# A change to a kernel

A Trainium2 kernel in raw Bass. Each change is traced through the code before it is run; then its result is given, and at the end why.

## The inputs

The reference program's inputs, by name, type and shape:

~~~text
L0_attn_x: float32 [4, 1024, 128]
L0_attn_Wq: float32 [1024, 128]
L0_attn_Wk: float32 [256, 128]
L0_attn_Wv: float32 [256, 128]
L0_attn_Wo: float32 [128, 1024]
L0_ffn_Wg: float32 [128, 8]
L0_ffn_W1: float32 [8, 128, 512]
L0_ffn_b1: float32 [8, 512]
L0_ffn_W2: float32 [8, 512, 128]
L0_ffn_b2: float32 [8, 128]
L0_c: float32 [4, 128]
L0_wmod: float32 [128, 768]
~~~

## The kernel

This version passes the check below. Parts that the changes do not touch are left out, as marked.

~~~python
from contextlib import ExitStack
import numpy as np
import concourse.bass as bass
from concourse import mybir
F32 = mybir.dt.float32
F32R = mybir.dt.float32r
BF16 = mybir.dt.bfloat16
I32 = mybir.dt.int32
U32 = mybir.dt.uint32
ALU = mybir.AluOpType
ACT = mybir.ActivationFunctionType
P = 128
BATCHES = 4
SEQ = 1024
HEADS, KV, D = 16, 4, 64
REP = HEADS // KV
SOFTCAP = 30.0
SCORE_SCALE = 1.0 / (D ** 0.5 * SOFTCAP)
EPS = 1e-5
EXPERTS, FF = 8, 512
FC = FF // P
TOKENS = BATCHES * SEQ
TILES = TOKENS // P
BATCH_TILES = SEQ // P
BLOCKS = TILES // 2
BT = 2 * P
CAP = TOKENS // EXPERTS
ST = CAP // P
HALF = P // 2
B = 32
HALVES = (slice(0, HALF), slice(HALF, P))
ROW_H, ROW_G, ROW_X, ROW_ID, ROW = 0, P, 2 * P, 3 * P, 400
# ... lines 33 to 41 stand in the diff
    ("k",): 4,
    ("logits", 0): 4, ("logits", 1): 2,
# ... lines 44 to 46 left out
    ("v",): 1,
    ("wo",): 1,
# ... lines 49 to 56 stand in the diff
    return t - (t + BATCH_TILES - 1) // BATCH_TILES
def mixes(t):
# ... lines 59 to 61 left out
def build(nc, x, wq, wk, wv, wo, wg, w1, b1, w2, b2, c, wmod, out):
# ... lines 63 to 65 left out
    with ctx:
# ... lines 67 to 72 left out
        def sems(*names):
            return [sem(n) for n in names]
        x_sb = sb("x_sb", [P, TILES, P])
        Q = sb("Q", [P, Q_RING, 2 * REP, BT])
        K = sb("K", [P, K_RING, 2, BT])
        V = sb("V", [P, V_RING, KV * D])
        VD = sb("VD", [P, VD_RING, KV * D])
        VM = sb("VM", [P, VM_RING, KV * D])
        PR = sb("PR", [P, P_RING, 2 * REP * P])
        PM = sb("PM", [P, P_RING, 2 * REP * P])
        O = sb("O", [P, 2, 2, REP * P])
        OH = sb("OH", [P, 2, 2, REP * P], F32R)
        OL = sb("OL", [P, 2, 2, REP * P], F32R)
# ... lines 86 to 88 left out
        R = sb("R", [P, REP * P])
# ... lines 90 to 95 left out
        WoH, WoL = sb("WoH", [P, 2 * REP, P], F32R), sb("WoL", [P, 2 * REP, P], F32R)
# ... lines 97 to 106 left out
        mod = sb("mod", [P, BATCHES, 3, P])
# ... lines 108 to 110 left out
        XN = sb("XN", [P, BT])
        XH, XL = sb("XH", [P, 2, BT], F32R), sb("XL", [P, 2, BT], F32R)
        stats1, mv1 = sb("stats1", [P, 2, 6]), sb("mv1", [P, TILES, 2])
        stats2, mv2 = sb("stats2", [P, 6]), sb("mv2", [P, TILES, 2])
        var1, rstd1, minus1, shift1 = sb("var1", [P, TILES]), sb("rstd1", [P, TILES]), sb("minus1", [P, TILES]), sb("shift1", [P, TILES])
        var2, rstd2 = sb("var2", [P, TILES]), sb("rstd2", [P, TILES])
        PAY = sb("PAY", [P, PAY_RING, ROW])
        h2T = sb("h2T", [P, P])
        logits, e8 = sb("logits", [P, TILES, 8]), sb("e8", [P, 8])
# ... lines 120 to 127 left out
        ident = sb("ident", [P, P])
        before = sb("before", [P, P])
        earlier = YT[:, 0:P]
# ... lines 131 to 133 left out
        neg_half = sb("neg_half", [P, 2])
# ... lines 135 to 137 left out
        rows = []
# ... lines 139 to 144 left out
        w2_sb = [at.rearrange("p (c n) -> p c n", n=P) for at in w2_at]
        w1_sb = w_stage[:, :].rearrange("p (e f) -> p e f", e=EXPERTS)
        hidden = [PM[:, 2 * n:2 * n + 2, :].rearrange("p a (b s) -> p (a b) s", s=CAP) for n in range(2)]
        xTH, xTL = xT[:, 0, :, :], xT[:, 1, :, :]
        w1H, w1L = (w[:, :].rearrange("p (n f) -> p n f", n=2) for w in (WqH, WqL))
        b2_row = V[:, 0:4, :].rearrange("p a (b n) -> p (a b) n", n=P)
        done_rows = [at[:, :].rearrange("p (s d) -> p s d", s=ST) for at in (sumsT, R)]
        own = pb("own", [P, 2, REP * P])
        turns = pb("turns", [P, 6, 512])
# ... lines 154 to 156 left out
        mod_out, empty_in, row_rest_in = sems("mod_out", "empty_in", "row_rest_in")
        pay_out = [sem(f"pay_out{n}") for n in range(PAY_RING)]
        x1_out = [sem(f"x1_out{n}") for n in range(PAY_RING)]
        rows_in = [sem(f"rows_in{n}") for n in range(EXPERTS)]
        w2_in = [sem(f"w2_in{n}") for n in range(EXPERTS)]
        mixed_in = [sem(f"mixed_in{n}") for n in range(VM_RING)]
        final_out = [sem(f"final_out{n}") for n in range(2)]
        consts, banks_cleared, c_exped, c_plus, c_inverted, silu_done, columns_done, rows_done, mod_kept, sa_kept, ca_kept = sems(
            "consts", "banks_cleared", "c_exped", "c_plus", "c_inverted", "silu_done", "columns_done", "rows_done", "mod_kept", "sa_kept", "ca_kept")
        cb_kept, sign_done, size_done, gate_half, gates_kept, weights_h, weights_l = sems(
            "cb_kept", "sign_done", "size_done", "gate_half", "gates_kept", "weights_h", "weights_l")
        ga_signed, ga_kept, ga_sized, ga_half, ga_done = sems("ga_signed", "ga_kept", "ga_sized", "ga_half", "ga_done")
        stats1_done, mv1_done, var1_done, rstd1_done, minus1_done, shift1_done, normed1, x_turned, xh_done, xf_done, xl_done = sems(
            "stats1_done", "mv1_done", "var1_done", "rstd1_done", "minus1_done", "shift1_done", "normed1", "x_turned", "xh_done", "xf_done", "xl_done")
        k_projected, k_kept, v_projected, v_kept, vd_done = sems("k_projected", "k_kept", "v_projected", "v_kept", "vd_done")
        q_projected = [sem(f"q_projected{g}") for g in range(KV)]
        q_kept = [sem(f"q_kept{n}") for n in range(KV)]
        scored, merged, tanhed, exped, masked, pv_done, summed = sems(
            "scored", "merged", "tanhed", "exped", "masked", "pv_done", "summed")
        sums_turned, inverted, spread_done, scaled, oh_done, ol_done = sems(
            "sums_turned", "inverted", "spread_done", "scaled", "oh_done", "ol_done")
        wo_done, yT_kept, y_turned, x1_done, stats2_done, mv2_done, var2_done, rstd2_done = sems(
            "wo_done", "yT_kept", "y_turned", "x1_done", "stats2_done", "mv2_done", "var2_done", "rstd2_done")
        n_done, m_done, h2_done, h2_turned, h2_kept, logits_done, l_kept, top_done, at_done, neg_done = sems(
            "n_done", "m_done", "h2_done", "h2_turned", "h2_kept", "logits_done", "l_kept", "top_done", "at_done", "neg_done")
        one_done, seen_done, e_done, gate_done, g_done, placed, slot_done, slot_i_done, id_done = sems(
            "one_done", "seen_done", "e_done", "gate_done", "g_done", "placed", "slot_done", "slot_i_done", "id_done")
# ... lines 184 to 189 stand in the diff
        stage_m = w_stage[:, (HEADS + 2 * KV) * D:(HEADS + 2 * KV) * D + 6 * P]
        stage_o = w_stage[:, EXPERTS * FF - HEADS * D:EXPERTS * FF].rearrange("p (i n) -> p i n", n=P)
        QH = HEADS * D // 2
        split = (
            (WkH[:, :], WkL[:, :], stage_k), (WqH[:, :QH], WqL[:, :QH], stage_q[:, :QH]), (WvH[:, :], WvL[:, :], stage_v),
            (WqH[:, QH:], WqL[:, QH:], stage_q[:, QH:]),
            (WoH[:, REP:, :], WoL[:, REP:, :], stage_o[:, REP:, :]), (WoH[:, :REP, :], WoL[:, :REP, :], stage_o[:, :REP, :]))
        SPLIT_K, SPLIT_Q0, SPLIT_V, SPLIT_Q1, SPLIT_O1, SPLIT_O0 = range(6)
        split_in = (wk_in, wq_in, wv_in, wq_in, wo_in, wo_in)
        CONSTS = 14
        turn_banks = [turns[:, n, :] for n in (0, 1)]
        up_banks = [own[:, 0, :], own[:, 1, :], turns[:, 2, :], turns[:, 3, :]]
        down_banks = [turns[:, n, :] for n in (4, 5)]
        bank = {}
        def program_sp(sp):
            x_v = x.rearrange("(b t p) d -> b p t d", t=BATCH_TILES, p=P)
            sorted_v = sorted_rows.rearrange("(e n p) r -> e p n r", e=EXPERTS, p=P)[:, :, 0:ST, :]
            sp.dma_start(x_sb[:, 0:BATCH_TILES, :], x_v[0]).then_inc(x_in[0], 16)
# ... lines 208 to 218 left out
            for e in range(EXPERTS):
                sp.dma_start(sorted_v[e], empty_row.unsqueeze(1).to_broadcast([P, ST, ROW])).then_inc(empty_in, 16)
# ... lines 221 to 224 left out
            sp.dma_start(mod[:, :, :, :].rearrange("p b j n -> p (b j n)"),
                         mod_dram.rearrange("b n -> (b n)").unsqueeze(0).to_broadcast([P, BATCHES * 3 * P])).then_inc(mod_in, 16)
# ... lines 227 to 238 left out
            def store_x(t):
                r = t % PAY_RING
                sp.wait_ge(x1_done, t + 1)
                sp.dma_start(out[t * P:(t + 1) * P, :], PAY[:, r, ROW_X:ROW_X + P]).then_inc(x1_out[r], 16)
            for e in range(-24, TILES - 14, 2):
# ... lines 244 to 251 left out
            sp.wait_ge(pv_done, TILES)
            sp.dma_start(b2_row, b2.unsqueeze(0).to_broadcast([P, EXPERTS, P])).then_inc(b2_in, 16)
            sp.wait_ge(empty_in, 16 * EXPERTS)
            sp.wait_ge(scored, 2 * TILES)
            for r in range(PAY_RING):
                sp.wait_ge(pay_out[r], 16 * (TILES // PAY_RING))
            for e in range(EXPERTS):
                if e == 0:
                    sp.dma_start(rows[e][:, :, 0:P], sorted_v[e][:, :, 0:P]).then_inc(rows_in[e], 16)
                    sp.dma_start(rows[e][:, :, P:ROW], sorted_v[e][:, :, P:ROW]).then_inc(row_rest_in, 16)
                    sp.wait_ge(oh_done, 2 * TILES)
                    sp.wait_ge(ol_done, 2 * TILES)
                    sp.wait_ge(summed, TILES)
                else:
                    sp.dma_start(rows[e], sorted_v[e]).then_inc(rows_in[e], 16)
                sp.dma_start(w2_sb[e], w2[e].rearrange("(c p) n -> p c n", p=P)).then_inc(w2_in[e], 16)
            for n in range(2):
                sp.wait_ge(final_out[n], 16 * ST * EXPERTS // 2)
# ... lines 270 to 276 stand in the diff
                return n, bank[use]
            def take_two(*use):
                n = HOME[use[0], use[1] % 2, *use[2:]]
# ... lines 280 to 282 left out
                bank[use] = turns[:, n:n + 2, :]
                return n, bank[use]
            def three_passes(dst, wh, wl, xh, xl):
                pe.matmul(dst, wh, xh, start=True, stop=False)
                pe.matmul(dst, wh, xl, start=False, stop=False)
                return pe.matmul(dst, wl, xh, start=False, stop=True)
            def turn_x(k):
                n, ps = take("x", k)
                pe.wait_ge(normed1, 2 * k + 2)
                for j in range(2):
                    last = pe.transpose(ps[:, j * P:(j + 1) * P], XN[:, j * P:(j + 1) * P], ident[:, :])
                last.then_inc(x_turned, 1)
                freed[n] = xl_done, k + 1
            def project_k(k):
                n, ps = take("k", k)
# ... lines 298 to 300 left out
                for c_ in range(2):
                    w = slice(c_ * P, (c_ + 1) * P)
                    last = three_passes(ps[:, c_ * BT:(c_ + 1) * BT], WkH[:, w], WkL[:, w], XH[:, k % 2, :], XL[:, k % 2, :])
                last.then_inc(k_projected, 1)
                freed[n] = k_kept, k + 1
            def project_v(k):
                n, ps = take("v", k)
# ... lines 308 to 310 left out
                for j in range(2):
                    tok, dst = slice(j * P, (j + 1) * P), ps[:, j * BT:(j + 1) * BT]
                    pe.matmul(dst, XH[:, k % 2, tok], WvH[:, :], start=True, stop=False)
                    pe.matmul(dst, XL[:, k % 2, tok], WvH[:, :], start=False, stop=False)
                    last = pe.matmul(dst, XH[:, k % 2, tok], WvL[:, :], start=False, stop=True)
                last.then_inc(v_projected, 1)
                freed[n] = v_kept, k + 1
            def project_q(k, g):
                n, ps = take("q", k, g)
# ... lines 320 to 322 left out
                for a in range(2):
                    w = slice((2 * g + a) * P, (2 * g + a + 1) * P)
                    last = three_passes(ps[:, a * BT:(a + 1) * BT], WqH[:, w], WqL[:, w], XH[:, k % 2, :], XL[:, k % 2, :])
                last.then_inc(q_projected[g], 1)
                freed[n] = q_kept[g], k + 1
            def score(t, h):
# ... lines 329 to 340 left out
                if first(t):
                    for half in range(2):
                        for a in range(2):
                            last = pe.matmul(own[HALVES[half], a, :].rearrange("p (r n) -> p r n", n=P),
# ... lines 345 to 347 left out
                n, ps = take_two("before", t, h)
# ... lines 349 to 352 left out
                for lo in range(P - B, -1, -B):
                    for a in range(2):
                        last = pe.matmul(ps[lo:lo + B, a, :].rearrange("p (r n) -> p r n", n=P)[:, :, 0:lo + B],
# ... lines 356 to 359 left out
            def attend(t):
                n, ps = take_two("pv", t)
# ... lines 362 to 373 left out
                for x in range(2):
                    for c in range(2):
                        v = V[:, t % V_RING, :] if first(t) else VM[:, t % VM_RING, :] if c else V[:, (t - 1) % V_RING, :]
                        for g in range(KV):
                            d = slice(g * D + 32 * x, g * D + 32 * x + 32)
                            last = pe.matmul(out_of(c, x, g), v[:, d], probabilities(PM if first(t) else PR, slice(0, P), g, c),
                                             start=(x == 0), stop=(x == 1 and first(t)), tile_position=(0, 32 * g))
                if not first(t):
                    for x in range(2):
                        for g in range(KV):
                            d = slice(g * D + 32 * x, g * D + 32 * x + 32)
                            for c in range(2):
                                last = pe.matmul(out_of(c, x, g), VD[HALVES[c], t % VD_RING, d], probabilities(PM, HALVES[c], g, c),
                                                 start=False, stop=(x == 1), tile_position=(HALF * c, 32 * g))
                last.then_inc(pv_done, 1)
                freed[n] = scaled, 2 * t + 1
                freed[n + 1] = scaled, 2 * t + 2
            def sums(t):
                n, ps = take("sums", t)
# ... lines 393 to 396 left out
                for g in range(KV):
                    p = (PM if first(t) else PR)[:, (2 * t + g // 2) % P_RING, :]
                    last = pe.matmul(ps[32 * g:32 * g + 32, :], ones32[:, :], p[:, (g % 2) * REP * P:(g % 2 + 1) * REP * P],
                                     start=True, stop=True, tile_position=(0, 32 * g))
                last.then_inc(summed, 1)
                freed[n] = sums_turned, t + 1
            def out_project(k):
# ... lines 404 to 416 stand in the diff
                n, ps = take("y", t)
                pe.wait_ge(yT_kept, t // 2 + 1)
                pe.transpose(ps[:, 0:P], YT[:, t % 2 * P:(t % 2 + 1) * P], ident[:, :]).then_inc(y_turned, 1)
                freed[n] = h2_done, t + 1
            def turn_h2(t):
                n, ps = take("h2", t)
                pe.wait_ge(h2_done, t + 1)
                pe.transpose(ps[:, 0:P], PAY[:, t % PAY_RING, ROW_H:ROW_H + P], ident[:, :]).then_inc(h2_turned, 1)
                freed[n] = h2_kept, t + 1
            def score_experts(t):
                n, ps = take("logits", t)
                pe.wait_ge(h2_kept, t + 1)
                pe.matmul(ps[:, 0:EXPERTS], h2T[:, :], Wg[:, :], start=True, stop=True).then_inc(logits_done, 1)
                freed[n] = l_kept, t + 1
            def count(t):
                n, ps = take("count", t)
                pe.wait_ge(one_done, t + 1)
                if t:
                    pe.wait_ge(seen_done, t)
                pe.matmul(ps[:, 0:EXPERTS], earlier_b[:, :], onehot[:, t, :], start=True, stop=False)
                pe.matmul(ps[:, 0:EXPERTS], ones_b[:, :], seen[:, t, :], start=False, stop=True).then_inc(placed, 1)
                freed[n] = slot_done, t + 1
            n, ps = take("columns")
# ... lines 440 to 442 left out
            for j in range(3):
                last = pe.matmul(ps[:, 4 * j:4 * j + BATCHES], stage_m[:, j * P:(j + 1) * P], siluT[:, :], start=True, stop=True)
            last.then_inc(columns_done, 1)
            freed[n] = ga_sized, 1
            n, ps = take("rows")
            pe.matmul(ps[0:BATCHES, 0:3 * P], siluT[:, :], stage_m[:, 3 * P:6 * P], start=True, stop=True).then_inc(rows_done, 1)
# ... lines 449 to 465 stand in the diff
                if is_tile(e + 14):
                    attend(e + 14)
                if is_tile(e + 16):
                    project_v(e // 2 + 8)
# ... lines 470 to 484 stand in the diff
                if is_tile(e + 18):
                    project_k(e // 2 + 9)
# ... lines 487 to 489 left out
                    attend(e + 15)
                if is_tile(e + 20):
# ... lines 492 to 499 stand in the diff
            def turn_rows(e):
                pe.wait_ge(rows_in[e], 16)
                if e >= 2:
                    pe.wait_ge(xTL_kept, e - 1)
                for s in range(ST):
                    last = pe.transpose(turn_banks[e % 2][:, s * P:(s + 1) * P], rows[e][:, s, ROW_H:ROW_H + P], ident[:, :])
                last.then_inc(rows_turned, 1)
            def up(e):
                pe.wait_ge(xTL_kept, e + 1)
                pe.wait_ge(w1L_kept, e + 1)
                for f in range(FC):
                    w = slice(f * P, (f + 1) * P)
                    if e:
                        pe.wait_ge(relu_done, FC * (e - 1) + f + 1)
                    three_passes(up_banks[f], w1H[:, e % 2, w], w1L[:, e % 2, w], xTH[:, e % 2, :],
                                 xTL[:, e % 2, :]).then_inc(up_done, 1)
            def down(e):
                pe.wait_ge(relu_done, FC * (e + 1))
                pe.wait_ge(w2_in[e], 16)
                for pair in range(2):
# ... lines 520 to 525 stand in the diff
                    last.then_inc(down_done, 1)
            turn_rows(0)
            up(0)
            turn_rows(1)
            for e in range(1, EXPERTS - 1):
                up(e)
                turn_rows(e + 1)
                down(e - 1)
            down(EXPERTS - 2)
            up(EXPERTS - 1)
            down(EXPERTS - 1)
        def program_act(act):
            def split_high(i):
                act.wait_ge(split_in[i], 16)
                act.activation(split[i][0], split[i][2], ACT.Copy).then_inc(weights_h, 1)
            def normalise1(t):
# ... lines 542 to 547 left out
            def high_x(k):
# ... lines 549 to 557 left out
                act.activation(XH[:, k % 2, :], bank["x", k][:, 0:BT], ACT.Identity, bias=sa_col[:, b:b + 1],
# ... lines 559 to 607 left out
            def keep_h2(t):
                act.wait_ge(h2_turned, t + 1)
                if t:
                    act.wait_ge(logits_done, t)
                act.activation(h2T[:, :], bank["h2", t][:, 0:P], ACT.Copy).then_inc(h2_kept, 1)
            def gate_row(t):
                act.wait_ge(gate_done, t + 1)
                if t == 0:
                    act.wait_ge(mod_in, 16)
                    act.wait_ge(empty_in, 16 * EXPERTS)
                if t >= PAY_RING:
                    act.wait_ge(pay_out[t % PAY_RING], 16 * (t // PAY_RING))
                act.activation(PAY[:, t % PAY_RING, ROW_G:ROW_G + P], mod[:, t // BATCH_TILES, 2, :], ACT.Copy,
                               scale=gate[:, t:t + 1]).then_inc(g_done, 1)
            def exp_gate(t):
                act.wait_ge(neg_done, t + 1)
                if t:
                    act.wait_ge(e_done, t)
                act.activation(e8[:, :], logits[:, t, :], ACT.Exp, bias=neg_top[:, t:t + 1],
                               accum_out=e_sum[:, t:t + 1]).then_inc(e_done, 1)
# ... lines 628 to 634 left out
            act.activation(mod3_flat, bank["rows",][0:BATCHES, 0:3 * P], ACT.Copy).then_inc(mod_kept, 1)
            for e in range(-18, TILES - 4, 2):
                if is_tile(e + 10):
# ... lines 638 to 644 stand in the diff
                if is_tile(e + 12):
                    keep_q(e // 2 + 6, 1)
# ... lines 647 to 653 left out
                    keep_q(e // 2 + 6, 3)
                if is_tile(e + 9):
# ... lines 656 to 669 stand in the diff
                if is_tile(e + 16):
# ... lines 671 to 673 left out
                if is_tile(e + 12):
# ... lines 675 to 696 stand in the diff
                act.activation(w1H[:, e % 2, :], w1_sb[:, e, :], ACT.Copy).then_inc(w1H_kept, 1)
            def high_rows(e):
                act.wait_ge(rows_turned, e + 1)
                if e >= 2:
                    act.wait_ge(up_done, FC * (e - 1))
                act.activation(xTH[:, e % 2, :], turn_banks[e % 2], ACT.Copy).then_inc(xTH_kept, 1)
            def relu(e):
                if e >= 2:
                    act.wait_ge(down_done, 2 * (e - 1))
                for f in range(FC):
                    act.wait_ge(up_done, FC * e + f + 1)
                    act.activation(hidden[e % 2][:, f, :], up_banks[f], ACT.Relu, bias=b1_col[:, e, f:f + 1]).then_inc(relu_done, 1)
            act.wait_ge(w1_in, 16)
            act.wait_ge(rest_in, 32)
            act.wait_ge(masked, 2 * TILES)
# ... lines 712 to 721 left out
        def program_dve(dve):
# ... lines 723 to 773 left out
            def add_x(t):
                r = t % PAY_RING
                dve.wait_ge(y_turned, t + 1)
                if t >= PAY_RING:
                    dve.wait_ge(pay_out[r], 16 * (t // PAY_RING))
                    dve.wait_ge(x1_out[r], 16 * (t // PAY_RING))
                elif t == 0:
                    dve.wait_ge(empty_in, 16 * EXPERTS)
                dve.tensor_tensor(PAY[:, r, ROW_X:ROW_X + P], bank["y", t][:, 0:P], x_sb[:, t, :], ALU.add).then_inc(x1_done, 1)
            def measure2(t):
                dve.wait_ge(x1_done, t + 1)
                if t:
                    dve.wait_ge(mv2_done, t)
                dve.bn_stats(stats2[:, :], PAY[:, t % PAY_RING, ROW_X:ROW_X + P]).then_inc(stats2_done, 1)
            def gather2(t):
                dve.wait_ge(stats2_done, t + 1)
                dve.bn_aggr(mv2[:, t, :], stats2[:, :]).then_inc(mv2_done, 1)
            def normalise2(t):
                dve.wait_ge(rstd2_done, t + 1)
                dve.tensor_scalar(bank["y", t][:, P:2 * P], PAY[:, t % PAY_RING, ROW_X:ROW_X + P], mv2[:, t, 0:1], rstd2[:, t:t + 1],
                                  ALU.subtract, ALU.mult).then_inc(n_done, 1)
            def modulate2(t):
                n = bank["y", t][:, P:2 * P]
                dve.wait_ge(n_done, t + 1)
                if t == 0:
                    dve.wait_ge(mod_in, 16)
                dve.tensor_tensor(n, n, mod[:, t // BATCH_TILES, 1, :], ALU.mult).then_inc(m_done, 1)
            def shift2(t):
                dve.wait_ge(m_done, t + 1)
                dve.tensor_tensor(PAY[:, t % PAY_RING, ROW_H:ROW_H + P], bank["y", t][:, P:2 * P], mod[:, t // BATCH_TILES, 0, :],
                                  ALU.add).then_inc(h2_done, 1)
            def keep_logits(t):
                dve.wait_ge(logits_done, t + 1)
                dve.tensor_copy(logits[:, t, :], bank["logits", t][:, 0:EXPERTS]).then_inc(l_kept, 1)
            def top8(t):
                dve.wait_ge(l_kept, t + 1)
                dve.max(top[:, t, :], logits[:, t, :]).then_inc(top_done, 1)
            def which(t):
                dve.wait_ge(top_done, t + 1)
                dve.max_index(top_at[:, t, :], top[:, t, :], logits[:, t, :]).then_inc(at_done, 1)
            def negate(t):
                dve.wait_ge(top_done, t + 1)
                dve.tensor_scalar(neg_top[:, t:t + 1], top[:, t, 0:1], -1.0, None, ALU.mult).then_inc(neg_done, 1)
            def invert_gate(t):
                dve.wait_ge(e_done, t + 1)
                dve.reciprocal(gate[:, t:t + 1], e_sum[:, t:t + 1]).then_inc(gate_done, 1)
            def locate(t):
                dve.wait_ge(placed, t + 1)
                if t:
                    dve.wait_ge(slot_done, t)
                dve.tensor_tensor_reduce(out=prod8[:, :], in0=bank["count", t][:, 0:EXPERTS], in1=onehot[:, t, :], scale=1.0,
                                         scalar=0.0, op0=ALU.mult, op1=ALU.add, accum_out=slot[:, t:t + 1]).then_inc(slot_done, 1)
            def prepare_silu():
# ... lines 827 to 831 left out
                dve.tensor_tensor(siluT[:, :], cT[:, :], c_r[:, :], ALU.mult).then_inc(silu_done, 1)
            def keep_columns():
                col = bank["columns",]
                dve.wait_ge(columns_done, 1)
                dve.tensor_copy(sa_col[:, :], col[:, 0:BATCHES]).then_inc(sa_kept, 1)
                dve.tensor_scalar(ca_col[:, :], col[:, 4:4 + BATCHES], 1.0, None, ALU.add).then_inc(ca_kept, 1)
# ... lines 838 to 840 left out
                dve.scalar_tensor_tensor(ga_size[:, :], ga_col[:, :], -1.0, col[:, 8:8 + BATCHES], ALU.mult, ALU.max).then_inc(ga_sized, 1)
                dve.wait_ge(ga_signed, 1)
                dve.wait_ge(ga_sized, 1)
                dve.scalar_tensor_tensor(ga_size[:, :], ga_size[:, :], 0.25, ga_sign[:, :], ALU.max, ALU.mult).then_inc(ga_half, 1)
                dve.wait_ge(ga_half, 1)
                dve.tensor_scalar(ga_col[:, :], ga_size[:, :], 2.0, None, ALU.mult).then_inc(ga_done, 1)
            def prepare_mod():
                gate_b = mod3[:, 2, :]
                dve.wait_ge(mod_kept, 1)
                dve.tensor_scalar(mod3[:, 1, :], mod3[:, 1, :], 1.0, None, ALU.add).then_inc(cb_kept, 1)
                dve.tensor_scalar(sign_b, gate_b, 0.0, 0.5, ALU.is_ge, ALU.subtract).then_inc(sign_done, 1)
                dve.scalar_tensor_tensor(size_b, gate_b, -1.0, gate_b, ALU.mult, ALU.max).then_inc(size_done, 1)
                dve.wait_ge(sign_done, 1)
                dve.wait_ge(size_done, 1)
                dve.scalar_tensor_tensor(size_b, size_b, 0.25, sign_b, ALU.max, ALU.mult).then_inc(gate_half, 1)
                dve.wait_ge(gate_half, 1)
                dve.tensor_scalar(gate_b, size_b, 2.0, None, ALU.mult).then_inc(gates_kept, 1)
# ... lines 858 to 864 stand in the diff
                    split_low(SPLIT_O0)
                if is_tile(e + 10):
                    scale(e + 10, 0)
# ... lines 868 to 899 stand in the diff
                if is_tile(e + 22):
                    measure1(e + 22)
# ... lines 902 to 908 stand in the diff
                if is_tile(e + 11):
# ... lines 910 to 919 left out
                    prepare_mod()
# ... lines 921 to 951 stand in the diff
            def low_rows(e):
                dve.wait_ge(xTH_kept, e + 1)
                dve.tensor_tensor(xTL[:, e % 2, :], turn_banks[e % 2], xTH[:, e % 2, :].bitcast(F32), ALU.subtract).then_inc(xTL_kept, 1)
            def finish(e):
                for pair in range(2):
                    n = 2 * e + pair + 1
                    tiles = slice(2 * pair, 2 * pair + 2)
                    dst, rw = done_rows[e % 2][:, tiles, :], rows[e][:, tiles, :]
                    dve.wait_ge(down_done, n)
                    if e == 0:
                        dve.wait_ge(b2_in, 16)
                        dve.wait_ge(row_rest_in, 16)
                    if e >= 2:
                        dve.wait_ge(final_out[e % 2], 16 * ST * (e // 2))
                    dve.tensor_tensor(dst, down_banks[pair][:, 0:2 * P].rearrange("p (s d) -> p s d", s=2),
                                      b2_row[:, e, :].unsqueeze(1).to_broadcast([P, 2, P]), ALU.add).then_inc(b2_added, 1)
                    dve.wait_ge(b2_added, n)
# ... lines 969 to 974 stand in the diff
            low_rows(1)
            for e in range(1, EXPERTS - 1):
# ... lines 977 to 984 stand in the diff
            pool.memset(ones_b[:, :], 1.0).then_inc(consts, 1)
            pool.memset(neg_half[:, :], -0.5).then_inc(consts, 1)
            pool.memset(PAY[:, :, :], 0.0).then_inc(consts, 1)
            pool.wait_ge(consts, 1)
            pool.affine_select(out=ident[:, :], in_=zeros[:, :], compare_op=ALU.not_equal, fill=1.0, base=0,
# ... lines 990 to 997 left out
            pool.iota(tok_id[:, :], pattern=[[P, TILES]], base=0, channel_multiplier=1).then_inc(consts, 1)
            pool.wait_ge(consts, 10)
            pool.tensor_copy(iota8[:, :], iota8i[:, :]).then_inc(consts, 1)
            pool.tensor_scalar(seen[:, 0, :], iota8i[:, :], float(TOKENS // P), None, ALU.mult).then_inc(consts, 1)
            pool.tensor_copy(earlier_b[:, :], earlier).then_inc(consts, 1)
            def rstd1_of(k):
                s = slice(2 * k, 2 * k + 2)
                pool.wait_ge(mv1_done, 2 * k + 2)
                pool.tensor_scalar(var1[:, s], mv1[:, s, 1], EPS, 1.0, ALU.add, ALU.mult).then_inc(var1_done, 1)
                pool.tensor_scalar(minus1[:, s], mv1[:, s, 0], -1.0, None, ALU.mult).then_inc(minus1_done, 1)
                pool.wait_ge(var1_done, k + 1)
                pool.tensor_tensor(rstd1[:, s], var1[:, s], neg_half[:, :], ALU.pow).then_inc(rstd1_done, 1)
                pool.wait_ge(rstd1_done, k + 1)
                pool.wait_ge(minus1_done, k + 1)
                pool.tensor_tensor(shift1[:, s], minus1[:, s], rstd1[:, s], ALU.mult).then_inc(shift1_done, 1)
# ... lines 1013 to 1036 left out
            def rstd2_of(t):
                pool.wait_ge(mv2_done, t + 1)
                pool.tensor_scalar(var2[:, t:t + 1], mv2[:, t, 1:2], EPS, 1.0, ALU.add, ALU.mult).then_inc(var2_done, 1)
                pool.wait_ge(var2_done, t + 1)
                pool.tensor_tensor(rstd2[:, t:t + 1], var2[:, t:t + 1], neg_half[:, 0:1], ALU.pow).then_inc(rstd2_done, 1)
            def mark(t):
                pool.wait_ge(at_done, t + 1)
                pool.tensor_scalar(onehot[:, t, :], iota8[:, :], top_at[:, t, 0:1], None, ALU.is_equal).then_inc(one_done, 1)
            def number_slot(t):
                pool.wait_ge(slot_done, t + 1)
                pool.tensor_copy(slot_i[:, t:t + 1], slot[:, t:t + 1]).then_inc(slot_i_done, 1)
            def add_seen(t):
                pool.wait_ge(one_done, t + 1)
                if t:
                    pool.wait_ge(seen_done, t)
                pool.tensor_tensor(seen[:, t + 1, :], seen[:, t, :], onehot[:, t, :], ALU.add).then_inc(seen_done, 1)
# ... lines 1053 to 1059 left out
            def scatter(t):
                r = t % PAY_RING
                pool.wait_ge(id_done, t + 1)
                pool.wait_ge(slot_i_done, t + 1)
                pool.wait_ge(g_done, t + 1)
                pool.indirect_dma_start(sorted_rows, bass.IndirectOffsetOnAxis(ap=slot_i[:, t:t + 1], axis=0), PAY[:, r, :], None,
                                        bounds_check=EXPERTS * TOKENS - 1, oob_is_err=False).then_inc(pay_out[r], 16)
# ... lines 1067 to 1084 stand in the diff
                    mask(e + 10, 1)
                if is_tile(e + 11):
                    differ(e + 11)
                if is_tile(e + 9):
                    low_o(e + 9, 0)
# ... lines 1090 to 1116 stand in the diff
        block = ctx.enter_context(nc.Block())
        block.tensor(program_pe)
# ... lines 1119 to 1122 left out
def kernel(L0_attn_x, L0_attn_Wq, L0_attn_Wk, L0_attn_Wv, L0_attn_Wo, L0_ffn_Wg, L0_ffn_W1, L0_ffn_b1,
# ... lines 1124 to 1127 left out
    arrays = {
        "x": ascon(L0_attn_x).reshape(TOKENS, P),
        "wq": ascon(np.transpose(np.reshape(L0_attn_Wq, (2, 2, REP, D, P)), (4, 0, 2, 1, 3))).reshape(P, HEADS * D),
        "wk": ascon(np.transpose(L0_attn_Wk)),
        "wv": ascon(np.transpose(L0_attn_Wv)),
        "wo": ascon(np.transpose(np.reshape(np.transpose(L0_attn_Wo), (KV, REP, 2, 32, P)), (0, 3, 2, 1, 4))).reshape(P, HEADS * D),
        "wg": ascon(L0_ffn_Wg),
        "w1": ascon(L0_ffn_W1),
        "b1": ascon(np.transpose(np.reshape(L0_ffn_b1, (EXPERTS, FC, P)), (2, 0, 1))),
# ... lines 1137 to 1147 left out
~~~

## The check

Each version is built for the chip and then run in the instruction-level simulator with its race detector on. The run must end, and the outputs must be finite and agree with the reference within bounds. A version can fail by a data race, a semaphore race, a deadlock, NaN or inf, wrong values, a read of memory that it has not written, or a refusal by the build. The simulator fills memory that was never written with NaN and refuses most reads of bytes that still belong to an earlier tile.

## Change 1, to the kernel above

~~~diff
--- before.py
+++ after.py
@@ -33,9 +33,10 @@
 NO_TOKEN = 1 << 20
 K_RING, Q_RING, V_RING, VD_RING, VM_RING, P_RING, PAY_RING = 3, 2, 6, 4, 4, 4, 4
 LAST = TILES - 1
+LAST_TWO = (TILES - 2, TILES - 1)
 OF_TILES = ("before", "pv", "sums", "y", "h2", "logits", "count")
 HOME = {
-    ("columns",): 0, ("rows",): 1,
+    ("columns",): 0, ("rows",): 1, ("warm",): 5,
     ("before", 0, 0): 2, ("before", 0, 1): 2, ("before", 1, 0): 2, ("before", 1, 1): 1,
     ("count", 0): 2, ("count", 1): 1,
     ("h2", 0): 4, ("h2", 1): 4,
@@ -49,8 +50,11 @@
     ("x",): 1,
     ("y", 0): 1, ("y", 1): 0,
 }
+LAST_HOME = {("y", 0): 0, ("y", 1): 2, ("h2", 0): 3, ("h2", 1): 4, ("logits", 0): 5, ("logits", 1): 0, ("count", 0): 3, ("count", 1): 4}
 def is_tile(t):
     return 0 <= t < TILES
+def in_turn(t):
+    return 0 <= t < TILES - 2
 def first(t):
     return t % BATCH_TILES == 0
 def later_tiles(t):
@@ -184,6 +188,7 @@
         rows_turned, xTH_kept, xTL_kept, w1H_kept, w1L_kept, up_done, relu_done, down_done, b2_added, g_scaled, x_added = sems(
             "rows_turned", "xTH_kept", "xTL_kept", "w1H_kept", "w1L_kept", "up_done", "relu_done", "down_done", "b2_added",
             "g_scaled", "x_added")
+        more_scaled, more_done = sems("more_scaled", "more_done")
         stage_q = w_stage[:, 0:HEADS * D]
         stage_k = w_stage[:, HEADS * D:(HEADS + KV) * D]
         stage_v = w_stage[:, (HEADS + KV) * D:(HEADS + 2 * KV) * D]
@@ -270,7 +275,10 @@
         def program_pe(pe):
             freed = [None] * 6
             def take(*use):
-                n = HOME[use[0], *(use[1] % 2, *use[2:])] if use[0] in OF_TILES else HOME[use[0], *use[2:]]
+                if use[1:] in ((TILES - 2,), (TILES - 1,)) and (use[0], use[1] % 2) in LAST_HOME:
+                    n = LAST_HOME[use[0], use[1] % 2]
+                else:
+                    n = HOME[use[0], *(use[1] % 2, *use[2:])] if use[0] in OF_TILES else HOME[use[0], *use[2:]]
                 if freed[n] is not None:
                     pe.wait_ge(freed[n][0], freed[n][1])
                 bank[use] = turns[:, n, :]
@@ -404,13 +412,15 @@
                 n, ps = take("wo", k)
                 if k == 0:
                     pe.wait_ge(weights_l, SPLIT_O0 + 1)
+                y = ps[:, 0:BT]
+                pe.wait_ge(oh_done, 4 * k + 4)
+                for i in range(2 * REP):
+                    oh = OH[:, :, :, i * HALF:(i + 1) * HALF]
+                    pe.matmul(y, WoH[:, i, :], oh, start=(i == 0), stop=False)
+                    pe.matmul(y, WoL[:, i, :], oh, start=False, stop=False)
                 pe.wait_ge(ol_done, 4 * k + 4)
-                y = ps[:, 0:BT]
                 for i in range(2 * REP):
-                    oh, ol = (o[:, :, :, i * HALF:(i + 1) * HALF] for o in (OH, OL))
-                    pe.matmul(y, WoH[:, i, :], oh, start=(i == 0), stop=False)
-                    pe.matmul(y, WoH[:, i, :], ol, start=False, stop=False)
-                    last = pe.matmul(y, WoL[:, i, :], oh, start=False, stop=(i == 2 * REP - 1))
+                    last = pe.matmul(y, WoH[:, i, :], OL[:, :, :, i * HALF:(i + 1) * HALF], start=False, stop=(i == 2 * REP - 1))
                 last.then_inc(wo_done, 1)
                 freed[n] = yT_kept, k + 1
             def turn_y(t):
@@ -449,17 +459,17 @@
             freed[n] = mod_kept, 1
             pe.wait_ge(consts, CONSTS)
             for e in range(-20, TILES - 8, 2):
-                if is_tile(e + 10):
+                if in_turn(e + 10):
                     turn_h2(e + 10)
                 if is_tile(e + 16):
                     project_q(e // 2 + 8, 1)
                     project_q(e // 2 + 8, 0)
                     project_q(e // 2 + 8, 3)
-                if is_tile(e + 9):
+                if in_turn(e + 9):
                     count(e + 9)
                 if is_tile(e + 14):
                     sums(e + 14)
-                if is_tile(e + 10):
+                if in_turn(e + 10):
                     score_experts(e + 10)
                 if is_tile(e + 15):
                     score(e + 15, 1)
@@ -470,15 +480,15 @@
                     score(e + 16, 0)
                 if is_tile(e + 12):
                     out_project(e // 2 + 6)
-                if is_tile(e + 10):
+                if in_turn(e + 10):
                     count(e + 10)
-                if is_tile(e + 11):
+                if in_turn(e + 11):
                     turn_h2(e + 11)
                 if is_tile(e + 18):
                     project_q(e // 2 + 9, 2)
-                if is_tile(e + 12):
+                if in_turn(e + 12):
                     turn_y(e + 12)
-                if is_tile(e + 11):
+                if in_turn(e + 11):
                     score_experts(e + 11)
                 if is_tile(e + 15):
                     sums(e + 15)
@@ -492,8 +502,19 @@
                     turn_x(e // 2 + 10)
                 if is_tile(e + 17):
                     score(e + 17, 0)
-                if is_tile(e + 13):
+                if in_turn(e + 13):
                     turn_y(e + 13)
+            for t in LAST_TWO:
+                turn_y(t)
+            for t in LAST_TWO:
+                turn_h2(t)
+            for t in LAST_TWO:
+                score_experts(t)
+            for t in LAST_TWO:
+                count(t)
+            n, ps = take("warm")
+            for i in range(5):
+                pe.matmul(ps[:, :], ident[:, :], mod[:, :, :, :].rearrange("p b j n -> p (b j n)")[:, 0:512], start=True, stop=True)
             for n in range(6):
                 pe.wait_ge(freed[n][0], freed[n][1])
             pe.wait_ge(tanhed, 2 * TILES)
@@ -520,6 +541,8 @@
                     if e:
                         pe.wait_ge(b2_added, 2 * (e - 1) + pair + 1)
                     for s in (2 * pair, 2 * pair + 1):
+                        if e == EXPERTS - 1 and s % 2:
+                            last.then_inc(down_done, 1)
                         for f in range(FC):
                             last = pe.matmul(down_banks[pair][:, s % 2 * P:(s % 2 + 1) * P], hidden[e % 2][:, f, s * P:(s + 1) * P],
                                              w2_sb[e][:, f, :], start=(f == 0), stop=(f == FC - 1))
@@ -638,7 +661,7 @@
                     expose(e + 10, 1)
                 if is_tile(e + 9):
                     high_o(e + 9, 0)
-                if is_tile(e + 6):
+                if in_turn(e + 6):
                     keep_h2(e + 6)
                 if is_tile(e + 14):
                     high_x(e // 2 + 7)
@@ -656,14 +679,14 @@
                     high_o(e + 9, 1)
                 if is_tile(e + 11):
                     weigh(e + 11, 1)
-                if is_tile(e + 5):
+                if in_turn(e + 5):
                     gate_row(e + 5)
                 if e == -12:
                     split_high(SPLIT_O1)
                     split_high(SPLIT_O0)
                 if is_tile(e + 12):
                     keep_v(e // 2 + 6)
-                if is_tile(e + 6):
+                if in_turn(e + 6):
                     exp_gate(e + 6)
                 if is_tile(e + 11):
                     expose(e + 11, 1)
@@ -675,22 +698,28 @@
                     weigh(e + 12, 0)
                 if is_tile(e + 8):
                     keep_y(e // 2 + 4)
-                if is_tile(e + 7):
+                if in_turn(e + 7):
                     keep_h2(e + 7)
-                if is_tile(e + 6):
+                if in_turn(e + 6):
                     gate_row(e + 6)
                 if is_tile(e + 14):
                     keep_q(e // 2 + 7, 2)
                     keep_k(e // 2 + 7)
                 if is_tile(e + 10):
                     high_o(e + 10, 0)
-                if is_tile(e + 7):
+                if in_turn(e + 7):
                     exp_gate(e + 7)
                 if is_tile(e + 10):
                     high_o(e + 10, 1)
                 if is_tile(e + 12):
                     weigh(e + 12, 1)
                     expose(e + 12, 0)
+            for t in LAST_TWO:
+                keep_h2(t)
+            for t in LAST_TWO:
+                exp_gate(t)
+            for t in LAST_TWO:
+                gate_row(t)
             def split_w1(e):
                 if e >= 2:
                     act.wait_ge(up_done, FC * (e - 1))
@@ -858,7 +887,7 @@
             dve.memset(turns[:, 0:4, :], 0.0).then_inc(banks_cleared, 1)
             prepare_silu()
             for e in range(-24, TILES - 6, 2):
-                if is_tile(e + 6):
+                if in_turn(e + 6):
                     negate(e + 6)
                 if e == -10:
                     split_low(SPLIT_O1)
@@ -868,32 +897,32 @@
                     scale(e + 10, 1)
                 if is_tile(e + 12):
                     merge(e + 12, 0)
-                if is_tile(e + 7):
+                if in_turn(e + 7):
                     normalise2(e + 7)
                     modulate2(e + 7)
                     shift2(e + 7)
-                if is_tile(e + 6):
+                if in_turn(e + 6):
                     locate(e + 6)
                     invert_gate(e + 6)
-                if is_tile(e + 8):
+                if in_turn(e + 8):
                     add_x(e + 8)
                     measure2(e + 8)
-                if is_tile(e + 7):
+                if in_turn(e + 7):
                     keep_logits(e + 7)
-                if is_tile(e + 8):
+                if in_turn(e + 8):
                     gather2(e + 8)
-                if is_tile(e + 7):
+                if in_turn(e + 7):
                     top8(e + 7)
                     negate(e + 7)
                 if is_tile(e + 11):
                     turn_sums(e + 11)
-                if is_tile(e + 8):
+                if in_turn(e + 8):
                     normalise2(e + 8)
-                if is_tile(e + 7):
+                if in_turn(e + 7):
                     which(e + 7)
                 if is_tile(e + 21):
                     gather1(e + 21)
-                if is_tile(e + 8):
+                if in_turn(e + 8):
                     modulate2(e + 8)
                 if is_tile(e + 12):
                     merge(e + 12, 1)
@@ -902,7 +931,7 @@
                 if is_tile(e + 11):
                     invert(e + 11)
                     spread(e + 11)
-                if is_tile(e + 8):
+                if in_turn(e + 8):
                     shift2(e + 8)
                 if is_tile(e + 23):
                     measure1(e + 23)
@@ -921,31 +950,47 @@
                 if is_tile(e + 16):
                     full_x(e // 2 + 8)
                     low_x(e // 2 + 8)
-                if is_tile(e + 9):
+                if in_turn(e + 9):
                     add_x(e + 9)
-                if is_tile(e + 7):
+                if in_turn(e + 7):
                     invert_gate(e + 7)
-                if is_tile(e + 9):
+                if in_turn(e + 9):
                     measure2(e + 9)
-                if is_tile(e + 7):
+                if in_turn(e + 7):
                     locate(e + 7)
-                if is_tile(e + 9):
+                if in_turn(e + 9):
                     gather2(e + 9)
                 if is_tile(e + 12):
                     turn_sums(e + 12)
-                if is_tile(e + 8):
+                if in_turn(e + 8):
                     keep_logits(e + 8)
                 if is_tile(e + 22):
                     gather1(e + 22)
                 if is_tile(e + 12):
                     invert(e + 12)
-                if is_tile(e + 8):
+                if in_turn(e + 8):
                     top8(e + 8)
                     which(e + 8)
                 if is_tile(e + 13):
                     merge(e + 13, 1)
                 if is_tile(e + 12):
                     spread(e + 12)
+            for t in LAST_TWO:
+                add_x(t)
+                measure2(t)
+                gather2(t)
+            for t in LAST_TWO:
+                normalise2(t)
+                modulate2(t)
+                shift2(t)
+            for t in LAST_TWO:
+                keep_logits(t)
+                top8(t)
+                which(t)
+                negate(t)
+            for t in LAST_TWO:
+                locate(t)
+                invert_gate(t)
             def low_w1(e):
                 dve.wait_ge(w1H_kept, e + 1)
                 dve.tensor_tensor(w1L[:, e % 2, :], w1_sb[:, e, :], w1H[:, e % 2, :].bitcast(F32), ALU.subtract).then_inc(w1L_kept, 1)
@@ -969,6 +1014,25 @@
                     dve.tensor_tensor(dst, dst, rw[:, :, ROW_G:ROW_G + P], ALU.mult).then_inc(g_scaled, 1)
                     dve.wait_ge(g_scaled, n)
                     dve.tensor_tensor(dst, dst, rw[:, :, ROW_X:ROW_X + P], ALU.add).then_inc(x_added, 1)
+            def prepare_last():
+                rw, more = rows[EXPERTS - 1], VM[:, 0:2, :].rearrange("p a (b n) -> p (a b) n", n=P)
+                dve.wait_ge(rows_in[EXPERTS - 1], 16)
+                dve.tensor_tensor(more, rw[:, :, ROW_G:ROW_G + P], b2_row[:, EXPERTS - 1, :].unsqueeze(1).to_broadcast([P, ST, P]),
+                                  ALU.mult).then_inc(more_scaled, 1)
+                dve.wait_ge(more_scaled, 1)
+                dve.tensor_tensor(more, more, rw[:, :, ROW_X:ROW_X + P], ALU.add).then_inc(more_done, 1)
+            def finish_last():
+                e = EXPERTS - 1
+                more = VM[:, 0:2, :].rearrange("p a (b n) -> p (a b) n", n=P)
+                dve.wait_ge(more_done, 1)
+                dve.wait_ge(final_out[e % 2], 16 * ST * (e // 2))
+                for s in range(ST):
+                    dst = done_rows[e % 2][:, s, :]
+                    dve.wait_ge(down_done, 2 * e + s + 1)
+                    dve.tensor_tensor(dst, down_banks[s // 2][:, s % 2 * P:(s % 2 + 1) * P], rows[e][:, s, ROW_G:ROW_G + P],
+                                      ALU.mult).then_inc(g_scaled, 1)
+                    dve.wait_ge(g_scaled, 2 * e + s + 1)
+                    dve.tensor_tensor(dst, dst, more[:, s, :], ALU.add).then_inc(x_added, 1)
             low_w1(0)
             low_w1(1)
             low_rows(0)
@@ -977,8 +1041,9 @@
                 low_w1(e + 1)
                 low_rows(e + 1)
                 finish(e - 1)
+            prepare_last()
             finish(EXPERTS - 2)
-            finish(EXPERTS - 1)
+            finish_last()
         def program_pool(pool):
             pool.memset(zeros[:, :], 0.0).then_inc(consts, 1)
             pool.memset(ones32[:, :], 1.0).then_inc(consts, 1)
@@ -1067,18 +1132,18 @@
             for e in range(-16, TILES - 4, 2):
                 if is_tile(e + 9):
                     mask(e + 9, 1)
-                if is_tile(e + 6):
+                if in_turn(e + 6):
                     rstd2_of(e + 6)
                 if is_tile(e + 16):
                     rstd1_of(e // 2 + 8)
                 if is_tile(e + 10):
                     differ(e + 10)
-                if is_tile(e + 4):
+                if in_turn(e + 4):
                     scatter(e + 4)
                 if is_tile(e + 8):
                     low_o(e + 8, 0)
                     low_o(e + 8, 1)
-                if is_tile(e + 5):
+                if in_turn(e + 5):
                     mark(e + 5)
                 if is_tile(e + 10):
                     mask(e + 10, 0)
@@ -1090,27 +1155,42 @@
                     low_o(e + 9, 1)
                 if is_tile(e + 6):
                     name_row(e + 6)
-                if is_tile(e + 5):
+                if in_turn(e + 5):
                     add_seen(e + 5)
                     number_slot(e + 5)
+                if in_turn(e + 7):
+                    rstd2_of(e + 7)
                 if is_tile(e + 7):
-                    rstd2_of(e + 7)
                     name_row(e + 7)
-                if is_tile(e + 6):
+                if in_turn(e + 6):
                     mark(e + 6)
-                if is_tile(e + 5):
+                if in_turn(e + 5):
                     scatter(e + 5)
                 if is_tile(e + 11):
                     mask(e + 11, 0)
-                if is_tile(e + 6):
+                if in_turn(e + 6):
                     add_seen(e + 6)
                     number_slot(e + 6)
+            s = slice(TILES - 2, TILES)
+            pool.wait_ge(mv2_done, TILES)
+            pool.tensor_scalar(var2[:, s], mv2[:, s, 1], EPS, 1.0, ALU.add, ALU.mult).then_inc(var2_done, 2)
+            pool.wait_ge(var2_done, TILES)
+            pool.tensor_tensor(rstd2[:, s], var2[:, s], neg_half[:, :], ALU.pow).then_inc(rstd2_done, 2)
+            for t in LAST_TWO:
+                mark(t)
+                add_seen(t)
+            for t in LAST_TWO:
+                number_slot(t)
+                scatter(t)
             for r in range(PAY_RING):
                 pool.wait_ge(x1_out[r], 16 * (TILES // PAY_RING))
             for e in range(EXPERTS):
                 for pair in range(2):
-                    pool.wait_ge(x_added, 2 * e + pair + 1)
+                    if e < EXPERTS - 1:
+                        pool.wait_ge(x_added, 2 * e + pair + 1)
                     for s in (2 * pair, 2 * pair + 1):
+                        if e == EXPERTS - 1:
+                            pool.wait_ge(x_added, 2 * e + s + 1)
                         pool.indirect_dma_start(
                             out, bass.IndirectOffsetOnAxis(ap=rows[e][:, s, ROW_ID:ROW_ID + 1].bitcast(I32), axis=0),
                             done_rows[e % 2][:, s, :], None, bounds_check=TOKENS - 1, oob_is_err=False).then_inc(final_out[e % 2], 16)
~~~

### Trace

1. Hunks in order.
 - Constants: `LAST_TWO` = (30, 31), `("warm",): 5`, `LAST_HOME`, `in_turn` (t < 30).
 - Semaphores: `more_scaled`, `more_done`.
 - `take`: alternative banks for tiles 30 and 31.
 - `out_project`: `oh_done` waited first, `ol_done` after the OH passes.
 - PE loop: guards become `in_turn`; tail for 30 and 31; five warm matmuls into bank 5.
 - `down`: an extra `down_done` for expert 7.
 - ACT and DVE: guards and tails.
 - DVE: `prepare_last` and `finish_last`, using VM[:, 0:2] and the down banks.
 - Pool: guards, a paired rstd2 with increments of 2, a tail, and per-s `x_added` waits for expert 7.

2. `take`. For ("y", 30), `use[1:]` is (30,), so n = 0; y31 → 2, h2 30 → 3, h2 31 → 4, logits 30 → 5, logits 31 → 0, count 30 → 3, count 31 → 4. ("sums", 30) is absent from `LAST_HOME` and falls through to HOME. ("warm",) has `use[1:]` = () and finds HOME[("warm",)] = 5. Each take waits on `freed[n]`: logits 31 on (h2_done, 31), count 30 on (h2_kept, 31), count 31 on (h2_kept, 32), warm on (l_kept, 31). Each value names the last reader of that bank, so reuse is ordered.

3. `out_project`. For k = 15 the waits are `oh_done` 64 and then `ol_done` 64. start is set at i = 0 of the first loop and stop at i = 7 of the second. The three products per i are all present. OL is read only after its own wait. Nothing is lost.

4. Is any tile dropped or done twice? PE's last trips: e = 18 does h2 and score 28, 29 and count 28; e = 20 does count(29) through `e + 9`. DVE at e = 22 does negate(28), locate(28), keep_logits(29), top8(29), negate(29), which(29), locate(29). ACT gate_row(29) and Pool scatter(28), scatter(29) fall at e = 24. The tails cover exactly 30 and 31.

5. Can the tails deadlock?
 - PE: turn_y 30, 31; DVE add_x(30) waits `y_turned` 31 and `pay_out[2]` 112, which tile 26 supplies; add_x(31) uses tile 27.
 - DVE gathers both, `mv2_done` reaches 32, Pool computes both rstd2, DVE's waits of 31 and 32 pass.
 - turn_h2(30), turn_h2(31), then score_experts(30) waits `h2_kept` 31; keep_h2(31) waits `logits_done` 31, set by score_experts(30). This moves on.
 - DVE negates both before locate. Pool mark(30), add_seen(30) need only `at_done` 31; count(31) needs `seen_done` 31. ACT exp_gate(31) needs `neg_done` 32, which precedes locate on DVE. gate_row(30) then meets `gate_done` 31 and scatter(30) follows.
 No cycle appears.

6. Pool's paired operations: `.then_inc(var2_done, 2)` takes 30 to 32, and `wait_ge(var2_done, TILES)` matches. `mv2[:, s, 1]` is [P, 2], as is `neg_half`. The Trainium skill's overview lists compute semaphores as incrementing by 1. Whether the builder refuses a 2 is not shown by the printed lines; this remains a minor risk.

7. Warm matmuls: lhsT `ident` [128, 128], rhs the first 512 of mod's 1536 fp32, output 512 fp32 = 2 KiB, one bank. Who wrote mod? The DMA behind `mod_in`, which DVE waited before `h2_done`, which PE waited. Later down matmuls reuse bank 5 on the same engine, with start. Whether some w2 buffer aliases mod stands in lines left out, so no finding.

8. `prepare_last`: VM[:, 0:2, :] is 512 floats, viewed as [P, 4, 128]; ST = 4. Last reader of VM is attend; `rows_in[7]` was issued by SP after `wait_ge(pv_done, TILES)`, so the write follows. b2_row was awaited in finish(0). `more_scaled` orders the in-place second step. An alias of VM with a w2 buffer would be in left-out lines. Expert 7's algebra, down·G + (b2·G + X), equals (down + b2)·G + X.

9. Counts at the end. `g_scaled` and `x_added` stand at 14 after finish(6); `finish_last` brings 15 to 18, and Pool waits 15 to 18. `final_out[1]` before expert 7: experts 1, 3, 5 × 4 × 16 = 192 = `16 * ST * 3`. `b2_added` reaches 14, enough for down(7)'s 13 and 14. `down_done`: 14 after expert 6; then s = 0 → 15, s = 1 → 16, s = 2 → 17, s = 3 → 18, and `last` at the added line is the preceding s's final matmul. Numbers agree.

10. Which bank does each of those belong to? `down_banks[pair][:, s % 2 * P:...]`: s = 0 and s = 1 both lie in turns bank 4, columns 0:128 and 128:256; s = 2 and 3 both in bank 5. Before, the only increment came after both s of a pair, so DVE read bank 4 while PE wrote bank 5. Now, for s = 0, DVE does `dve.wait_ge(down_done, 2 * e + s + 1)` = 15 and reads bank 4 over all 128 partitions. After signalling 15, PE goes straight into the four s = 1 matmuls, writing bank 4 on the same four quadrants.

11. Is there a wait holding PE back? Inside the s loop there is none; `b2_added` 13 was met before s = 0. `relu_done` and `w2_in[7]` were also earlier. Does DVE hold back until s = 1 ends? Its wait is 15, not 16; `more_done` is long past and `final_out[1]` concerns older scatters. Nothing orders the s = 0 read against the s = 1 writes. The same happens in bank 5 for s = 2 (value 17) against s = 3.

12. Disjoint columns do not rescue it: the Trainium skill's PSUM page says two engines on the same bank × quadrant at once collide even on disjoint columns, and that guarding must be by bank × quadrant. The start flag of s = 1 clears only written bits, so s = 0's data is intact; the hazard is the bank access itself.

13. Weighing. Tail order, counts and tile banks close. The increment of 2 and the unseen aliases are merely possible. The unordered DVE read against PE writes in banks 4 and 5 follows from printed lines, so the forecast is a PSUM bank conflict while the last expert is finished. Some doubt remains whether the detector counts disjoint columns of one bank.

Verdict before the run: it fails with a data race (chance of passing: 24 in 100).

### Result

The version failed with a data race.

~~~text
PsumBankConflict: PSUM bank conflict (core 0): DVE READ(turns) and the earlier PE WRITE(turns) both use PSUM bank 6, partitions 0-31, and nothing orders them: the earlier instruction is PE instruction #3425 and engine DVE is only synchronized with PE instructions through #3421.
Prior Instruction I-4668 :  PE Matmult out=[dt.float32@turns_set+2176:[[3072, 128], [1, 128]]] in=[dt.float32@VD_set+896:[[1024, 128], [1, 128]], dt.float32@PM_set+3712:[[4096, 128], [1, 128]]] start_tensor_calc=False stop_tensor_calc=True tile_size=(128, 128) tile_position=(0, 0)  update:S[down_done]++1
Current Instruction I-8480 : DVE TensorTensor wait:S[down_done]>=15 out=[dt.float32@R_set:[[512, 128], [1, 128]]] in=[dt.float32@turns_set+2048:[[3072, 128], [1, 128]], dt.float32@PR_set+1728:[[4096, 128], [1, 128]]] op=AluOpType.mult  update:S[g_scaled]++1
~~~

## Trying a fix

Steps 10 and 11 found this: DVE's `down_done` 15 reaches PE #3421, whereas #3425, the fourth s = 1 matmul, writes offset 2176 beside the read at 2048 in bank 6, `down_banks[0]`. A repair that keeps per-s handoff gives each s of expert 7 its own bank; `up_banks` offers four.

~~~diff
--- before.py
+++ after.py
@@ -544,6 +544,7 @@
                         if e == EXPERTS - 1 and s % 2:
                             last.then_inc(down_done, 1)
+                        dst = up_banks[s][:, 0:P] if e == EXPERTS - 1 else down_banks[pair][:, s % 2 * P:(s % 2 + 1) * P]
                         for f in range(FC):
-                            last = pe.matmul(down_banks[pair][:, s % 2 * P:(s % 2 + 1) * P], hidden[e % 2][:, f, s * P:(s + 1) * P],
+                            last = pe.matmul(dst, hidden[e % 2][:, f, s * P:(s + 1) * P],
                                              w2_sb[e][:, f, :], start=(f == 0), stop=(f == FC - 1))
                     last.then_inc(down_done, 1)
@@ -1030,5 +1031,5 @@
                     dst = done_rows[e % 2][:, s, :]
                     dve.wait_ge(down_done, 2 * e + s + 1)
-                    dve.tensor_tensor(dst, down_banks[s // 2][:, s % 2 * P:(s % 2 + 1) * P], rows[e][:, s, ROW_G:ROW_G + P],
+                    dve.tensor_tensor(dst, up_banks[s][:, 0:P], rows[e][:, s, ROW_G:ROW_G + P],
                                       ALU.mult).then_inc(g_scaled, 1)
                     dve.wait_ge(g_scaled, 2 * e + s + 1)
~~~

`down(7)` waits `relu_done` 32, after ACT's last read of all four `up_banks`, and `up(7)` is their last earlier writer on PE. Each DVE read then meets only finished writes in its bank, and both pairs of s are cured. Counts 15 to 18 stay as they were. What remains is a second fault in the last scatters or in left-out aliases, which the stop at the first read may have hidden; that seems unlikely. Chance of passing: 88 in 100.

The patched version passed the check.

The run confirms that with `up_banks[s]` for expert 7 the version passes; the patched version was not run on a chip. The patch cures the fault: both conflicting pairs of s get separate banks, and the handoff per s stays. It gives up no part of the change. `down(7)` still waits `b2_added` 13 and 14, which guard `down_banks` that it no longer writes; dropping those waits was not tried.

## Why change 1 failed

The deciding rule, from the message and the Trainium skill's PSUM page, is that accesses by two engines need order per bank and quadrant, even for disjoint columns. Before the change, `down_done` rose once per pair, after both s of a bank, and PE's next write there waited for `b2_added`.

On a chip an overlap raises `PSUM_COLLISION` and the read mostly returns wrong data, by the same page; not run.

The trace in hindsight. The forecast was right. Steps 10 and 11 decided it, and step 12 supplied the bank rule. Recounted: `down_done` 15 to 18, `b2_added` 13 and 14, `final_out[1]` 192, `pay_out[2]` 112.

The result settles step 13's doubt about disjoint columns. The patched version keeps the increments of 2 from step 6, the warm matmuls and VM[:, 0:2], so the build and simulator accept them. Steps 7 and 8 left possible aliases to left-out lines; the passing run reported no fault from them. The bank 5 conflict (value 17 against s = 3) is not named by the message; the patched version does not have it.

To carry over. When a completion signal is split so that a reader starts earlier, check whether the producer's next writes fall in the same PSUM bank and quadrants with nothing that orders them after the read, and not only whether the columns differ.
